# A change to a kernel

A Trainium2 kernel in raw Bass. Each change is traced through the code before it is run; then its result is given, and at the end why.

## The inputs

The reference program's inputs, by name, type and shape:

~~~text
x: float32 [16, 256, 512]
ctx_1024: float32 [16, 256, 512]
mask_Bx1x1xS2_if1: int32 [16, 1, 1, 256]
mask_BxS2_bk0: bool [16, 256]
L0_xattn_Wv: float32 [512, 512]
L0_xattn_bv: float32 [512]
L0_xattn_Wk: float32 [512, 512]
L0_xattn_bk: float32 [512]
L0_xattn_Wq: float32 [512, 512]
L0_xattn_bq: float32 [512]
L0_xattn_Wo: float32 [512, 512]
L0_xattn_bo: float32 [512]
L0_ffn_w_gate: float32 [2048, 512]
L0_ffn_w_up: float32 [2048, 512]
L0_ffn_w_down: float32 [512, 2048]
L1_xattn_ln_g: float32 [512]
L1_xattn_ln_b: float32 [512]
L1_xattn_Wq: float32 [512, 512]
L1_xattn_Wkv: float32 [512, 1024]
L1_xattn_Wo: float32 [512, 512]
L1_ffn_w_gate: float32 [8, 512]
L1_ffn_w1: float32 [8, 512, 256]
L1_ffn_w2: float32 [8, 256, 512]
L1_ffn_w3: float32 [8, 512, 256]
L1_ffn_sw1: float32 [512, 512]
L1_ffn_sw2: float32 [512, 512]
L1_ffn_sw3: float32 [512, 512]
L1_ffn_expert_bias: float32 [8]
~~~

## The kernel

This version passes the check below. Parts that the changes do not touch are left out, as marked.

~~~python
import concourse.bass as bass
from concourse import mybir
from contextlib import ExitStack
F32 = mybir.dt.float32
F32R = mybir.dt.float32r
BF16 = mybir.dt.bfloat16
U32 = mybir.dt.uint32
ALU = mybir.AluOpType
ACT = mybir.ActivationFunctionType
AX = mybir.AxisListType
P = 128
BATCH, SEQ, DIM = 16, 256, 512
# ... lines 13 to 19 left out
def wait_for(engine, semaphore, count):
    if not isinstance(count, int) or count > 0:
        engine.wait_ge(semaphore, count)
def wait_apart(engine, semaphore, count):
    if not isinstance(count, int) or count > 0:
        engine.wait_ge(semaphore, count)
        engine.nop(nofuse=True)
class Element:
    def __init__(self, index, parity, count, group=2):
        self.index, self.par, self.count, self.group = index + parity // group, parity % group, count, group
# ... lines 30 to 36 left out
def run_elements(engine, count, iteration, ahead=2, group=2):
    for par in range(group):
        iteration(Element(0, par, count, group))
    with engine.Fori(1, (count - ahead) // group) as index:
        for par in range(group):
# ... lines 42 to 53 left out
def rows_of(t, el, tiles=QT):
    return t[bass.ts(el.n, tiles * P), :].rearrange("(t p) d -> p t d", p=P)
def attention_phase(nc, tag, heads, x_in, ctx_in, mask_in, mask_value, x_out, w_views, q_bias, k_bias,
# ... lines 57 to 64 left out
    with ExitStack() as ctx:
# ... lines 66 to 74 left out
        ident = sb("ident", [P, P])
# ... lines 76 to 148 left out
        with nc.Block() as block:
# ... lines 150 to 201 left out
            def _(pool):
                clear_semaphores(nc, spent)
                nc.gpsimd.memset(ident[:], 0.0).then_inc(ident_zero, 1)
                nc.gpsimd.memset(neg_half[:], -0.5).then_inc(consts_ready, 1)
                pool.wait_ge(ident_zero, 1)
                nc.gpsimd.affine_select(out=ident[:], in_=ident[:], compare_op=ALU.not_equal, fill=1.0, base=0,
# ... lines 208 to 257 left out
            def _(act):
                def hi_of_weight(name):
# ... lines 260 to 263 left out
                    nc.scalar.activation(w[:, HI].rearrange("p k n -> p (k n)"), stage, ACT.Copy).then_inc(w_hi, 1)
                    if name == "Wq" and normed_twice:
                        act.wait_ge(qbias_mm, 1)
                        nc.scalar.activation(cols[:, BQ], o_bank[:, 0:KC], ACT.Copy).then_inc(cols_ready, 1)
# ... lines 268 to 270 left out
                def hi_of(el, u):
# ... lines 272 to 274 left out
                    if u[0] == "v":
                        nc.scalar.activation(vb[:, el.par, t], src[:], ACT.Copy).then_inc(v_done, 1)
                    elif u[0] == "t":
                        dst = {"c": cT, "x": xnT}[u[1]]
                        nc.scalar.activation(dst[:, HI, :, t * P:(t + 1) * P],
                                             src[:].rearrange("p (k n) -> p k n", k=KC), ACT.Copy) \
                            .then_inc(hi_done, 1)
                    else:
                        dst = {"q": qT, "k": kT}[u[0]]
                        fs, bias = feature_rows(u)
                        if bias is None:
                            nc.scalar.activation(dst[:, el.par, HI, fs[0]:fs[0] + 2].rearrange("p f n -> p (f n)"),
                                                 src[:], ACT.Copy).then_inc(hi_done, 1)
# ... lines 288 to 300 left out
                def probs_out(el, p):
                    h = 2 * p + 1
                    act.wait_ge(pt_done, el.n * heads + h + 1)
                    nc.scalar.activation(pT[:, (h // hpg) % 2, h % hpg].rearrange("p t n -> p (t n)"),
                                         pt_bank[:], ACT.Copy).then_inc(odd_out, 1)
                def attn_hi(el, g):
                    act.wait_ge(pv_done, el.n * GROUPS + g + 1)
                    if v_bias is None:
                        nc.scalar.activation(oT[:, HI, g], o_bank[:, 0:SEQ], ACT.Copy).then_inc(othi_done, 1)
# ... lines 310 to 491 left out
            def _(pe):
# ... lines 493 to 505 left out
                def use(el, u):
# ... lines 507 to 517 left out
                    if u[0] == "t":
# ... lines 519 to 524 left out
                        for k in range(KC):
                            last = nc.tensor.transpose(dst[:, k * P:(k + 1) * P], src[:, k * P:(k + 1) * P], ident[:])
# ... lines 527 to 563 left out
                def transpose_probs(el, h):
# ... lines 565 to 567 left out
                    for kt in range(QT):
                        for t in range(QT):
                            last = nc.tensor.transpose(pt_bank[:, kt * SEQ + t * P:kt * SEQ + (t + 1) * P],
                                                       probs[:, p % ring, m, t, kt * P:(kt + 1) * P], ident[:])
# ... lines 572 to 630 left out
def ternary_ffn_phase(nc, tag, x_in, x_out, w_gate, w_up, w_down, spent=(), tiles=TOK // P):
# ... lines 632 to 637 left out
    with ExitStack() as ctx:
# ... lines 639 to 648 left out
        ident = sb("ident", [P, P], BF16)
# ... lines 650 to 723 left out
        with nc.Block() as block:
# ... lines 725 to 760 left out
            def _(pool):
                clear_semaphores(nc, spent)
                nc.gpsimd.memset(ident[:], 0.0).then_inc(ident_zero, 1)
                nc.gpsimd.memset(ones[:], 1.0).then_inc(consts_ready, 1)
                pool.wait_ge(ident_zero, 1)
                nc.gpsimd.affine_select(out=ident[:], in_=ident[:], compare_op=ALU.not_equal, fill=1.0, base=0,
# ... lines 767 to 818 left out
            def _(act):
# ... lines 820 to 824 left out
                def integers(n):
                    for c in range(SLICES):
                        act.wait_ge(w_rounded, n * SLICES + c + 1)
                        nc.scalar.activation(piece(tern, n, c), piece(raw, n, c), ACT.Copy, bias=-MAGIC) \
# ... lines 829 to 835 left out
                def turned_x(el):
                    act.wait_ge(tx_done, el.n + 1)
                    nc.scalar.activation(xqT[:, el.par].rearrange("p k n -> p (k n)"), tx_bank[:, 0:DIM],
                                         ACT.Copy).then_inc(tx_out, 1)
# ... lines 840 to 847 left out
                def turned_h(el):
                    for m in range(IK // 8):
                        act.wait_ge(th_done, el.n * TH + m + 1)
                        nc.scalar.activation(hqT[:, el.par, 8 * m:8 * m + 8].rearrange("p k n -> p (k n)"),
                                             th_bank[m][:], ACT.Copy).then_inc(th_out, 1)
# ... lines 853 to 954 left out
            def _(pe):
# ... lines 956 to 962 left out
                def turn(m):
                    for i, (n, dst, src) in enumerate(turns):
# ... lines 965 to 969 left out
                        for k, at in enumerate(src):
                            last = nc.tensor.transpose(t_bank[i % 3][:, k * P:(k + 1) * P], tern[:, n, at:at + P],
                                                       ident[:])
# ... lines 973 to 979 left out
                def turn_x(el):
                    pe.wait_ge(xq_ready, el.n + 1)
                    wait_for(pe, tx_out, el.n)
                    for k in range(KC):
                        last = nc.tensor.transpose(tx_bank[:, k * P:(k + 1) * P], xq[:, el.par, k * P:(k + 1) * P], ident[:])
# ... lines 985 to 995 left out
                def turn_h(el):
# ... lines 997 to 1000 left out
                    for m in range(TH):
                        for k in range(8):
                            c = (8 * m + k) * P
                            last = nc.tensor.transpose(th_bank[m][:, k * P:(k + 1) * P], hq[:, el.par, c:c + P], ident[:])
# ... lines 1005 to 1026 left out
def routed_ffn_phase(nc, tag, x_in, out, w_gate, w1, w2, w3, sw1, sw2, sw3, expert_bias, spent=(), tiles=TOK // P):
    EXPERTS, HID = w1.shape[0], w1.shape[2]
    GROUPS = EXPERTS // 2
    PAIRS = EXPERTS * EXPERTS
    HK = HID // P
    NE = tiles * EXPERTS
    with ExitStack() as ctx:
# ... lines 1034 to 1039 left out
        ident = sb("ident", [P, P])
# ... lines 1041 to 1050 left out
        with ExitStack() as shared:
# ... lines 1052 to 1056 left out
            with ExitStack() as stage1:
# ... lines 1058 to 1091 left out
                with nc.Block() as block:
# ... lines 1093 to 1133 left out
                    def _(pool):
                        clear_semaphores(nc, spent)
                        nc.gpsimd.memset(ident[:], 0.0).then_inc(ident_zero, 1)
# ... lines 1137 to 1139 left out
                        nc.gpsimd.affine_select(out=ident[:], in_=ident[:], compare_op=ALU.not_equal, fill=1.0,
# ... lines 1141 to 1162 left out
                    def _(act):
                        for i, (n, k) in enumerate(turns):
                            act.wait_ge(w_turned, i + 1)
                            nc.scalar.activation(sw[n][:, HI, k], w_bank[i % 4][:], ACT.Copy) \
                                .then_inc(w_hi, 1)
                        def hi_x(el):
                            act.wait_ge(tx_done, el.n + 1)
                            nc.scalar.activation(xnT_full[:, el.par], tx_bank[:], ACT.Copy).then_inc(tx_full, 1)
                            nc.scalar.activation(xnT[:, el.par, HI], tx_bank[:], ACT.Copy).then_inc(tx_hi, 1)
# ... lines 1172 to 1175 left out
                        def hi_h(el):
                            act.wait_ge(th_done, el.n + 1)
                            nc.scalar.activation(hidT[:, el.par, HI], th_bank[:], ACT.Copy).then_inc(th_hi, 1)
# ... lines 1179 to 1250 left out
                    def _(pe):
                        pe.wait_ge(ident_ready, 2)
                        pe.wait_ge(gate_loaded, 16)
                        for k in range(KC):
                            last = nc.tensor.transpose(z_bank[:, k * EXPERTS:(k + 1) * EXPERTS],
                                                       raw_gate[0:EXPERTS, k * P:(k + 1) * P],
                                                       ident[0:EXPERTS, 0:EXPERTS])
                        last.then_inc(gate_ready, 1)
                        for i, (n, k) in enumerate(turns):
# ... lines 1260 to 1263 left out
                            for o in range(KC):
                                last = nc.tensor.transpose(w_bank[i % 4][:, o * P:(o + 1) * P],
                                                           raw[:, n, o, k * P:(k + 1) * P], ident[:])
# ... lines 1267 to 1269 left out
                        def turn(bank, src, done):
                            for k in range(KC):
                                last = nc.tensor.transpose(bank[:, k * P:(k + 1) * P], src[:, k * P:(k + 1) * P], ident[:])
# ... lines 1273 to 1322 left out
            with ExitStack() as stage2:
# ... lines 1324 to 1331 left out
                inverse = rsb("inverse", [P, tiles])
                expo = rsb("expo", te)
                prob = rsb("prob", te)
                score = rsb("score", te)
                gscore = rsb("gscore", [P, tiles, GROUPS])
                grank = rsb("grank", [P, tiles, GROUPS])
                gkeep = rsb("gkeep", [P, tiles, GROUPS])
                gdrop = rsb("gdrop", [P, tiles, GROUPS])
                masked = rsb("masked", te)
                group_first = rsb("group_first", [P, tiles, GROUPS * GROUPS])
                expert_first = rsb("expert_first", [P, tiles, PAIRS])
                lower_e = rsb("lower_e", [P, EXPERTS, EXPERTS])
                rank = rsb("rank", te)
                chosen = rsb("chosen", te)
                counts = rsb("counts", [P, EXPERTS])
                before = rsb("before", [P, EXPERTS, EXPERTS])
                run_start = rsb("run_start", [P, EXPERTS])
                run_end = rsb("run_end", [P, EXPERTS])
                past = rsb("past", tc)
                run = rsb("run", [P, tiles, 2])
                row = rsb("row", [P, tiles, 2])
                choice = rsb("choice", tc)
                marked = rsb("marked", tc)
                picked = rsb("picked", tc)
                position = rsb("position", [P, tiles, 2])
                choice_no = rsb("choice_no", [P, 2])
                expert_no = rsb("expert_no", [P, EXPERTS])
                ones = rsb("ones", [P, P])
                bias_row = rsb("bias_row", [P, EXPERTS])
                count_bank = lg_bank[:, NE:]
                table_bank = rbank("table_bank", PAIRS)
                onehot = rsb("onehot", [P, 4, 2, PAIRS], F32R)
                wcol = rsb("wcol", [P, 4, 2])
                onehotT = rsb("onehotT", [PAIRS, 4, 2 * P], F32R)
                act_a = rsb("act_a", [P, 4, 2, HID])
                hrow = rsb("hrow", [P, 4, 2, HID])
                hsplit = rsb("hsplit", [P, 4, 2, 2, HID], F32R)
                hsum = rsb("hsum", [PAIRS, HID])
                hsumT = rsb("hsumT", [P, HK, PAIRS])
                ohT_bank = [rbank(f"ohT{i}", PAIRS) for i in range(2)]
                ab_bank = [[rbank(f"ab{i}{c}") for c in range(2)] for i in range(2)]
                sum_bank = table_bank
                end_bank = lg_bank
                (oh_ready, ohT_done, ohT_out, ab_done, asilu_done, hrow_done, hhi_done, hlo_done, sum_done, hsum_ready, hsumT_done,
                 hsumT_ready, y_done, first_done, first_stored) = [sem(n) for n in (
                     "oh_ready ohT_done ohT_out ab_done asilu_done hrow_done hhi_done hlo_done sum_done hsum_ready hsumT_done "
                     "hsumT_ready y_done first_done first_stored").split()]
                first = [Element(0, n, tiles, 4) for n in range(3)]
                (bias_loaded, shifted, exp_ready, route_step, consts_step, consts_ready, counts_ready, counted,
                 table_done, table_hi, table_lo) = [
                     sem(n) for n in (
                         "bias_loaded shifted exp_ready route_step consts_step route_consts counts_ready counted "
                         "table_done table_hi table_lo").split()]
                with nc.Block() as block:
                    @block.sync
                    def _(sp):
                        sp.dma_start(bias_row[:], expert_bias.rearrange("(a n) -> a n", a=1).broadcast_to([P, EXPERTS])) \
                          .then_inc(bias_loaded, 16)
                        sp.wait_ge(first_done, 1)
                        sp.dma_start(out[0:EXPERTS, :], first_out[:]).then_inc(first_stored, 16)
                        sp.wait_ge(first_stored, 16)
                    @block.gpsimd
                    def _(pool):
                        exact = dict(allow_small_or_imprecise_dtypes=True)
                        nc.gpsimd.memset(group_first[:], 0.0).then_inc(consts_ready, 1)
                        nc.gpsimd.memset(expert_first[:], 0.0).then_inc(consts_ready, 1)
                        nc.gpsimd.memset(lower_e[:], 1.0).then_inc(consts_step, 1)
                        pool.wait_ge(consts_step, 1)
                        nc.gpsimd.affine_select(out=lower_e[:], in_=lower_e[:], compare_op=ALU.is_gt, fill=0.0, base=0,
                                                pattern=[[1, EXPERTS], [-1, EXPERTS]], channel_multiplier=0) \
                            .then_inc(consts_ready, 1)
                        nc.gpsimd.memset(ones[:], 1.0).then_inc(consts_ready, 1)
                        for t, pattern, each in ((position, [[2 * P, tiles], [1, 2]], 2), (choice_no, [[1, 2]], 0),
                                                 (expert_no, [[1, EXPERTS]], 0), (pair_no, [[1, PAIRS]], 0)):
                            nc.gpsimd.iota(t[:], pattern=pattern, base=0, channel_multiplier=each, **exact) \
                                .then_inc(consts_ready, 1)
                    @block.scalar
                    def _(act):
                        act.wait_ge(shifted, 1)
                        nc.scalar.activation(expo[:], expo[:], ACT.Exp).then_inc(exp_ready, 1)
# ... lines 1412 to 1420 stand in the diff
                                act.wait_ge(ab_done, el.n * 2 + c + 1)
                                nc.scalar.activation(act_a[:, el.par, c], ab_bank[el.par % 2][c][:, 0:HID], ACT.Silu,
                                                     scale=wcol[:, el.par, c:c + 1]).then_inc(asilu_done, 1)
                        def hi(el):
                            wait_for(act, sum_done, el.n - 3)
                            for c in range(2):
                                act.wait_ge(hrow_done, el.n * 2 + c + 1)
                                nc.scalar.activation(hsplit[:, el.par, c, HI], hrow[:, el.par, c], ACT.Copy).then_inc(hhi_done, 1)
                        for el in first:
                            ohT(el)
                        silu(first[0])
                        silu(first[1])
                        def iteration(el):
                            hi(el)
                            if el.has(2):
                                silu(el.plus(2))
                            if el.has(3):
                                ohT(el.plus(3))
                        run_elements(act, tiles, iteration, ahead=4, group=4)
                        act.wait_ge(hsumT_done, 1)
                        nc.scalar.activation(hsumT[:].rearrange("p k n -> p (k n)"), end_bank[:, 0:HK * PAIRS], ACT.Copy) \
                            .then_inc(hsumT_ready, 1)
                    @block.vector
                    def _(dve):
                        count = [0]
                        def step(ins):
                            count[0] += 1
                            ins.then_inc(route_step, 1)
                            dve.wait_ge(route_step, count[0])
                        V = nc.vector
                        def over_experts(ap):
                            return ap.unsqueeze(2).broadcast_to([P, ap.shape[1], EXPERTS])
                        def ranks(dst, src, first, n):
                            for d in range(1, n):
                                low, high = src[:, :, 0:n - d], src[:, :, d:n]
                                V.tensor_tensor(first[:, :, d * n:(n - 1) * (n + 1) + 1:n + 1], low, high, ALU.is_ge)
                                last = V.tensor_tensor(first[:, :, d:(n - d - 1) * (n + 1) + d + 1:n + 1], low, high, ALU.is_lt)
                            step(last)
                            step(V.reduce_sum(dst, first.rearrange("p t (a b) -> p t a b", b=n), AX.X))
                        def by_choice(ap):
                            return ap.unsqueeze(2).broadcast_to(tc)
                        lg = lg_bank[:, 0:NE].rearrange("p (t e) -> p t e", e=EXPERTS)
                        step(V.reduce_max(top[:], lg, AX.X))
                        V.tensor_tensor(expo[:], lg, over_experts(top[:]), ALU.subtract).then_inc(shifted, 1)
                        dve.wait_ge(exp_ready, 1)
                        step(V.reduce_sum(total[:], expo[:], AX.X))
                        step(V.reciprocal(inverse[:], total[:]))
                        step(V.tensor_tensor(prob[:], expo[:], over_experts(inverse[:]), ALU.mult))
                        dve.wait_ge(bias_loaded, 16)
                        step(V.tensor_tensor(score[:], prob[:], bias_row[:].unsqueeze(1).broadcast_to(te), ALU.add))
                        halves = score[:].rearrange("p t (g a) -> p t g a", a=2)
                        step(V.tensor_tensor(gscore[:], halves[:, :, :, 0], halves[:, :, :, 1], ALU.add))
                        dve.wait_ge(consts_ready, 8)
                        ranks(grank[:], gscore[:], group_first[:], GROUPS)
                        step(V.tensor_scalar(gkeep[:], grank[:], 1.5, None, ALU.is_lt))
                        step(V.tensor_scalar(gdrop[:], gkeep[:], -1.0, BIG, ALU.add, ALU.mult))
                        mp = masked[:].rearrange("p t (g a) -> p t g a", a=2)
                        for a in range(2):
                            step(V.tensor_tensor(mp[:, :, :, a], halves[:, :, :, a], gkeep[:], ALU.mult))
                            step(V.tensor_tensor(mp[:, :, :, a], mp[:, :, :, a], gdrop[:], ALU.add))
                        ranks(rank[:], masked[:], expert_first[:], EXPERTS)
                        step(V.tensor_scalar(chosen[:], rank[:], 1.5, None, ALU.is_lt))
                        V.reduce_sum(counts[:], chosen[:].rearrange("p t e -> p e t"), AX.X).then_inc(counts_ready, 1)
                        step(V.tensor_tensor(choice[:], by_choice(rank[:]), choice_no[:].unsqueeze(1).unsqueeze(3)
                                             .broadcast_to(tc), ALU.is_equal))
                        V.tensor_tensor(marked[:], choice[:], expert_no[:].unsqueeze(1).unsqueeze(1).broadcast_to(tc),
                                        ALU.mult)
                        step(V.tensor_tensor(picked[:], choice[:], by_choice(prob[:]), ALU.mult))
                        V.reduce_sum(row[:], marked[:], AX.X)
                        step(V.reduce_sum(weight[:], picked[:], AX.X))
                        dve.wait_ge(counted, 1)
                        step(V.tensor_tensor(before[:], count_bank[:, 0:EXPERTS].unsqueeze(1)
                                             .broadcast_to([P, EXPERTS, EXPERTS]), lower_e[:], ALU.mult))
                        step(V.reduce_sum(run_start[:], before[:], AX.X))
                        step(V.tensor_tensor(run_end[:], run_start[:], count_bank[:, 0:EXPERTS], ALU.add))
                        step(V.tensor_tensor(past[:], position[:].unsqueeze(3).broadcast_to(tc),
                                             run_end[:].unsqueeze(1).unsqueeze(1).broadcast_to(tc), ALU.is_ge))
                        step(V.reduce_sum(run[:], past[:], AX.X))
                        step(V.scalar_tensor_tensor(pair[:], run[:], float(EXPERTS), row[:], ALU.mult, ALU.add))
                        dve.wait_ge(table_hi, 1)
                        V.tensor_tensor(table[:, LO], table_bank[:], table[:, HI].bitcast(F32), ALU.subtract) \
                            .then_inc(table_lo, 1)
                        def one_hot(el):
                            wait_for(dve, sum_done, el.n - 3)
                            nc.vector.tensor_copy(wcol[:, el.par], weight[:, bass.ds(el.n, 1)].rearrange("p a c -> p (a c)"))
                            nc.vector.tensor_tensor(onehot[:, el.par], pair_no[:].unsqueeze(1).broadcast_to([P, 2, PAIRS]),
                                                    pair[:, bass.ds(el.n, 1)].rearrange("p a c -> p (a c)").unsqueeze(2)
                                                    .broadcast_to([P, 2, PAIRS]), ALU.is_equal).then_inc(oh_ready, 1)
                        def hidden(el):
                            dve.wait_ge(oh_ready, el.n + 1)
                            wait_for(dve, sum_done, el.n - 3)
                            for c in range(2):
                                dve.wait_ge(asilu_done, el.n * 2 + c + 1)
                                nc.vector.scalar_tensor_tensor(hrow[:, el.par, c], ab_bank[el.par % 2][c][:, HID:2 * HID],
                                                               wcol[:, el.par, c:c + 1], act_a[:, el.par, c],
                                                               ALU.mult, ALU.mult).then_inc(hrow_done, 1)
                        def lo(el):
                            for c in range(2):
                                dve.wait_ge(hhi_done, el.n * 2 + c + 1)
                                nc.vector.tensor_tensor(hsplit[:, el.par, c, LO], hrow[:, el.par, c],
                                                        hsplit[:, el.par, c, HI].bitcast(F32), ALU.subtract).then_inc(hlo_done, 1)
                        for el in first:
                            one_hot(el)
                        hidden(first[0])
                        hidden(first[1])
                        def iteration(el):
                            if el.has(3):
                                one_hot(el.plus(3))
                            lo(el)
                            if el.has(2):
                                hidden(el.plus(2))
                        run_elements(dve, tiles, iteration, ahead=4, group=4)
                        dve.wait_ge(sum_done, tiles)
                        nc.vector.tensor_copy(hsum[:], sum_bank[:, 0:HID]).then_inc(hsum_ready, 1)
                        dve.wait_ge(y_done, 1)
                        nc.vector.tensor_tensor(first_out[:], ab_bank[0][0][0:EXPERTS, :], first_out[:], ALU.add) \
                            .then_inc(first_done, 1)
                    @block.tensor
                    def _(pe):
                        pe.wait_ge(first_ready, 2)
                        pe.wait_ge(experts_loaded, 3 * EXPERTS * 16)
                        for e in range(EXPERTS):
                            if e == EXPERTS - 2:
                                pe.wait_ge(counts_ready, 1)
                                pe.wait_ge(consts_ready, 8)
                                nc.tensor.matmul(count_bank[:, 0:EXPERTS], ones[:], counts[:], start=True, stop=True) \
                                    .then_inc(counted, 1)
                            window = slice(PAIRS - e * EXPERTS, 2 * PAIRS - e * EXPERTS)
                            for k in range(KC):
                                last = nc.tensor.matmul(table_bank[:], xT_first[:, k, window], ew13[:, e, k],
                                                        start=(e == 0 and k == 0), stop=(e == EXPERTS - 1 and k == KC - 1))
# ... lines 1552 to 1566 stand in the diff
                                                            table[:, part], start=(part == HI), stop=(part == LO))
                                last.then_inc(ab_done, 1)
                        def add_up(el):
                            for c in range(2):
                                pe.wait_ge(hlo_done, el.n * 2 + c + 1)
                                for part in (HI, LO):
                                    last = nc.tensor.matmul(
                                        sum_bank[:, 0:HID], onehot[:, el.par, c], hsplit[:, el.par, c, part],
                                        start=((c, part) == (0, HI) and isinstance(el.n, int) and el.n == 0),
                                        stop=((c, part) == (1, LO) and isinstance(el.n, int) and el.n == tiles - 1),
                                        skip_group_check=True)
                            last.then_inc(sum_done, 1)
                        for el in first:
                            turn(el)
                        pick(first[0])
                        pick(first[1])
                        def iteration(el):
                            if el.has(2):
                                pick(el.plus(2))
                            if el.has(3):
                                turn(el.plus(3))
                            add_up(el)
                        run_elements(pe, tiles, iteration, ahead=4, group=4)
                        pe.wait_ge(hsum_ready, 1)
                        for k in range(HK):
                            last = nc.tensor.transpose(end_bank[:, k * PAIRS:(k + 1) * PAIRS], hsum[:, k * P:(k + 1) * P],
                                                       ident[0:PAIRS, 0:PAIRS])
                        last.then_inc(hsumT_done, 1)
                        pe.wait_ge(hsumT_ready, 1)
                        for e in range(EXPERTS):
                            for k in range(HK):
                                last = nc.tensor.matmul(ab_bank[0][0][0:EXPERTS, :], hsumT[:, k, e * EXPERTS:(e + 1) * EXPERTS],
                                                        ew2[:, e, k], start=(e == 0 and k == 0),
                                                        stop=(e == EXPERTS - 1 and k == HK - 1))
                        last.then_inc(y_done, 1)
def decoder_kernel(nc, x, ctx_1024, mask_if, mask_bk, a_wv, a_bv, a_wk, a_bk, a_wq, a_bq, a_wo, a_bo, f_gate, f_up, f_down,
                   c_gain, c_bias, c_wq, c_wkv, c_wo, m_gate, m_w1, m_w2, m_w3, m_sw1, m_sw2, m_sw3, m_bias, out):
    def rows(t):
        return t.rearrange("b s d -> (b s) d")
    def internal(name, shape):
        return nc.dram_tensor(name, shape, F32, kind="Internal").ap()
    x_rows, ctx_rows, out_rows = rows(x), rows(ctx_1024), rows(out)
    x1, x2, x3 = [internal(n, (TOK, DIM)) for n in ("x1", "x2", "x3")]
    spent_a = attention_phase(
        nc, "a", 16, x_rows, ctx_rows, mask_if.rearrange("b o q k -> (b o q) k"), -1e20, x1,
                    (a_wq, a_wk, a_wv, a_wo), a_bq, a_bk, a_bv, a_bo, None, None)
    spent_b = ternary_ffn_phase(nc, "b", x1, x2, f_gate, f_up, f_down, spent=spent_a)
    attention_phase(nc, "c", 8, x2, ctx_rows, mask_bk, -1e30, x3, (c_wq, c_wkv[:, 0:DIM], c_wkv[:, DIM:2 * DIM], c_wo),
                    None, None, None, None, c_gain, c_bias, spent=spent_b)
    routed_ffn_phase(nc, "m", x3, out_rows, m_gate, m_w1, m_w2, m_w3, m_sw1, m_sw2, m_sw3, m_bias)
INPUTS = ["x", "ctx_1024", "mask_Bx1x1xS2_if1", "mask_BxS2_bk0", "L0_xattn_Wv", "L0_xattn_bv", "L0_xattn_Wk",
          "L0_xattn_bk", "L0_xattn_Wq", "L0_xattn_bq", "L0_xattn_Wo", "L0_xattn_bo", "L0_ffn_w_gate", "L0_ffn_w_up",
          "L0_ffn_w_down", "L1_xattn_ln_g", "L1_xattn_ln_b", "L1_xattn_Wq", "L1_xattn_Wkv", "L1_xattn_Wo",
          "L1_ffn_w_gate", "L1_ffn_w1", "L1_ffn_w2", "L1_ffn_w3", "L1_ffn_sw1", "L1_ffn_sw2", "L1_ffn_sw3",
          "L1_ffn_expert_bias"]
def kernel(**inputs):
    import numpy as np
    import concourse.bacc as bacc
    from concourse.bass_utils import run_bass_kernel_spmd
    nc = bacc.Bacc("TRN2", target_bir_lowering=False, num_devices=1)
    arrays, args = {}, []
    for name in INPUTS:
        a = np.ascontiguousarray(inputs[name])
        arrays[f"in_{name}_dram"] = a
        args.append(nc.dram_tensor(f"in_{name}_dram", a.shape, mybir.dt.from_np(a.dtype), kind="ExternalInput").ap())
    args.append(nc.dram_tensor("out_0_dram", (BATCH, SEQ, DIM), F32, kind="ExternalOutput").ap())
    decoder_kernel(nc, *args)
    return run_bass_kernel_spmd(nc, [arrays], core_ids=[0]).results[0]["out_0_dram"]
~~~

## The check

Each version is built for the chip and then run in the instruction-level simulator with its race detector on. The run must end, and the outputs must be finite and agree with the reference within bounds. A version can fail by a data race, a semaphore race, a deadlock, NaN or inf, wrong values, a read of memory that it has not written, or a refusal by the build. The simulator fills memory that was never written with NaN and refuses most reads of bytes that still belong to an earlier tile.

## Change 1, to the kernel above

~~~diff
--- before.py
+++ after.py
@@ -1412,9 +1412,11 @@
                         act.wait_ge(table_done, 1)
                         nc.scalar.activation(table[:, HI], table_bank[:], ACT.Copy).then_inc(table_hi, 1)
                         def ohT(el):
+                            wait_for(act, ab_done, (el.n - 3) * 2)
                             act.wait_ge(ohT_done, el.n + 1)
-                            wait_for(act, ab_done, (el.n - 3) * 2)
-                            nc.scalar.activation(onehotT[:, el.par], ohT_bank[el.par % 2][:, 0:2 * P], ACT.Copy).then_inc(ohT_out, 1)
+                            for c in range(2):
+                                nc.scalar.activation(onehotT[:, el.par, c * P:(c + 1) * P],
+                                                     ohT_bank[el.par % 2][:, c * P:(c + 1) * P], ACT.Copy).then_inc(ohT_out, 1)
                         def silu(el):
                             wait_for(act, hrow_done, (el.n - 3) * 2)
                             for c in range(2):
@@ -1552,15 +1554,15 @@
                         last.then_inc(table_done, 1)
                         def turn(el):
                             wait_apart(pe, oh_ready, el.n + 1)
-                            wait_apart(pe, ohT_out, el.n - 1)
+                            wait_apart(pe, ohT_out, (el.n - 1) * 2)
                             for c in range(2):
                                 last = nc.tensor.transpose(ohT_bank[el.par % 2][:, c * P:(c + 1) * P], onehot[:, el.par, c].bitcast(F32), ident[:])
                             last.then_inc(ohT_done, 1)
                         def pick(el):
-                            pe.wait_ge(ohT_out, el.n + 1)
                             if isinstance(el.n, int) and el.n == 0:
                                 pe.wait_ge(table_lo, 1)
                             for c in range(2):
+                                pe.wait_ge(ohT_out, el.n * 2 + c + 1)
                                 wait_for(pe, hrow_done, el.n * 2 + c - 3)
                                 for part in (HI, LO):
                                     last = nc.tensor.matmul(ab_bank[el.par % 2][c][:], onehotT[:, el.par, c * P:(c + 1) * P],
~~~

### Trace

1. The hunks in order, without judgement.
- `ohT` (scalar queue): `wait_for(act, ab_done, (el.n - 3) * 2)` moves ahead of `act.wait_ge(ohT_done, el.n + 1)`. The one 256-column copy becomes two 128-column copies from `ohT_bank[el.par % 2]` to `onehotT[:, el.par]`, each adding 1 to `ohT_out`.
- `turn` (PE queue): the `ohT_out` count goes from `el.n - 1` to `(el.n - 1) * 2`.
- `pick` (PE queue): the `ohT_out` wait moves inside the `c` loop, with count `el.n * 2 + c + 1`, after the `table_lo` wait and before the `hrow_done` wait.

2. Does every user of `ohT_out` follow the doubled count? Stage 2 is printed apart from gaps covered by the diff. The name appears in the semaphore list, `ohT`, `turn` and `pick` only. ACT is the sole incrementer. `tiles` is 4096/128 = 32, so the last value is 64. Element n produces 2n+1 and then 2n+2.

3. Does `turn` still protect the PSUM bank? Element n writes `ohT_bank[n % 2]`, last read by ACT for n-2. Both copies of n-2 are complete at 2(n-2)+2 = 2(n-1).
- n=0 gives -2 and n=1 gives 0; both are ints and skipped, with no previous user in this loop.
- n=2 waits for 2, both copies of element 0. n=17 waits for 32, through element 15. n=31 waits for 60, through element 29.
The second half is therefore covered, not only the first. While `turn(n)` writes one bank, ACT may still read the other for n-1, as the two-entry list gives them separate tiles.

4. Can `pick` read a half before it is copied? For n=0, c=0 it waits for 1, and c=1 waits for 2. For n=17 these are 35 and 36; for n=31, 63 and 64. Each matmul reads `onehotT[:, el.par, c * P:(c + 1) * P]`, which is exactly the range written by the copy that raises that value. The Trainium skill's PSUM page says that the ScalarE queue is strict FIFO and that an increment attached to an engine instruction fires on its completion, so 2n+1 cannot come from the second copy. No other engine increments it, hence the threshold is unambiguous.

5. While PE runs c=0, ACT may be copying c=1. Is that a new conflict? ACT reads `ohT_bank` in PSUM and writes the other 128 columns of `onehotT`. PE reads the first 128 columns from SBUF and writes `ab_bank[el.par % 2][0]`. The bytes in SBUF are disjoint, and `ab_bank` is a separate PSUM tile from `ohT_bank`. The declarations use the default width for all of them; the earlier code already let ACT copy out one `ohT` bank while PE matmuls wrote `ab_bank`, in the prologue, with `ohT(2)` beside `pick(0)`. The body of `rbank` is left out.

6. Is reuse of the four `onehotT` slots still guarded on both copies? Element n reuses n-4, whose two `ab_done` increments end at 2(n-4)+2 = 2(n-3). n=4 waits for 2, n=17 for 28, n=31 for 56. The wait stands before the loop, so the second copy follows it in the same queue. `ohT_done >= n+1` also precedes both copies, and that increment sits on the second transpose. TensorE matmuls complete in program order, so it covers both halves.

7. Do the swapped waits make a cycle? ACT needs both conditions before the first copy in either order. At start, PE does `turn(0)`, `turn(1)`, then `turn(2)` waiting for `ohT_out >= 2`; ACT's `ohT(0)` needs only `ohT_done >= 1`, so 2 arrives. `pick(0)` then waits for `table_lo`, raised by DVE before `one_hot`, and `turn(0)` already waited for `oh_ready`. In the middle, `iteration(14)` on PE runs `pick(16)` needing 33 and 34, which ACT gave in `iteration(13)` through `ohT(16)`. That one needs `ab_done >= 26`, from `pick(12)`. At the tail, `pick(31)` comes in `iteration(29)`, after `ohT(31)` in ACT's `iteration(28)`. It closes.

8. Are `ab_bank` overwrites still ordered? The `hrow_done` count 2n+c-3 names the product of element n-2, half c: 2(n-2)+c+1. It is untouched, and still before the first matmul of each half.

9. Are operands and waits legal? Each copy reads 64 partitions by 128 fp32 from PSUM and writes F32R into SBUF at a 512-byte multiple; dtypes match the earlier copy. Matmul slices are unchanged. A pair of `ohT_out` and `hrow_done` register waits stood before c=0 already; now c=1 has the same pair. The nop-separated waits in `turn` remain.

10. No fault was found. The riskiest access is the c=0 matmul starting while ACT copies the other half; `pe.wait_ge(ohT_out, el.n * 2 + c + 1)` with disjoint columns closes it, and `(el.n - 1) * 2` closes the bank reuse. The forecast is a pass, with small doubt left to the unseen bank helper and wait lowering.

Verdict before the run: it passes the check (chance of passing: 94 in 100).

### Result

The version passed the check.

## Why change 1 passed

A near version failed with a data race:

~~~text
PsumBankConflict: PSUM bank conflict (core 0): Activation READ(m_ohT0) and the earlier PE WRITE(m_ohT0) both use PSUM bank 2, partitions 0-31, and nothing orders them: the earlier instruction is PE instruction #13738 and engine Activation is only synchronized with PE instructions through #13737.
Prior Instruction I-13819 :  PE Matmult out=[dt.float32@m_ohT0_set+128:[[512, 64], [1, 128]]] in=[dt.float32@m_ident_set:[[128, 128], [1, 128]], dt.float32@m_onehot_set+64:[[512, 128], [1, 64]]] start_tensor_calc=True stop_tensor_calc=True is_transpose=True tile_size=(128, 64) tile_position=(0, 0)  update:S[m_ohT_done]++1
[cut]
~~~

From that version to this one:

~~~diff
--- before.py
+++ after.py
@@ -1414,6 +1414,6 @@
                         def ohT(el):
                             wait_for(act, ab_done, (el.n - 3) * 2)
+                            act.wait_ge(ohT_done, el.n + 1)
                             for c in range(2):
-                                act.wait_ge(ohT_done, el.n * 2 + c + 1)
                                 nc.scalar.activation(onehotT[:, el.par, c * P:(c + 1) * P],
                                                      ohT_bank[el.par % 2][:, c * P:(c + 1) * P], ACT.Copy).then_inc(ohT_out, 1)
@@ -1557,6 +1557,6 @@
                             wait_apart(pe, ohT_out, (el.n - 1) * 2)
                             for c in range(2):
-                                nc.tensor.transpose(ohT_bank[el.par % 2][:, c * P:(c + 1) * P], onehot[:, el.par, c].bitcast(F32), ident[:]) \
-                                    .then_inc(ohT_done, 1)
+                                last = nc.tensor.transpose(ohT_bank[el.par % 2][:, c * P:(c + 1) * P], onehot[:, el.par, c].bitcast(F32), ident[:])
+                            last.then_inc(ohT_done, 1)
                         def pick(el):
                             if isinstance(el.n, int) and el.n == 0:
~~~

The easiest place to break is the now-split copy out of `ohT_bank[el.par % 2]`. The two transposes of one element write different 128-column halves of the same bank, so ACT must not read half 0 while PE still writes half 1.

Two lines keep this right. `last.then_inc(ohT_done, 1)` stands after the `c` loop, so the increment belongs to the second transpose. `act.wait_ge(ohT_done, el.n + 1)` precedes both copies. The Trainium skill's PSUM page says matmuls complete in program order, so this wait covers both halves.

The near version incremented after each transpose and waited for `el.n * 2 + c + 1` per half. Its message names PE instruction #13738, writing `m_ohT0_set+128`, with Activation synchronized only through #13737. Thus #13738 is a half-1 transpose. The ACT read is likely the half-0 copy, though the message prints only `READ(m_ohT0)`.

The columns were disjoint, but the rule goes by bank and partitions: the message names bank 2, partitions 0-31, and the PSUM page says to guard by bank × quadrant, not address.

Splitting the later handoff is safe because `onehotT` is SBUF and each `pick` half waits for its own copy. Bank reuse waits for both copies through `(el.n - 1) * 2`.

The trace in hindsight. The forecast was right. Step 6 decided it: one `ohT_done` on the second transpose precedes both copies. It did not name the bank conflict this prevents, and step 10 ranked the `pick` matmul as riskiest instead.

Step 2 is false in "Stage 2 is printed apart from gaps covered by the diff": a block after `with ExitStack() as stage2:` is also left out and not in the diff. The default width in step 5 agrees with the message: `[[512, 64], [1, 128]]` gives `m_ohT0` rows of 512 elements on 64 partitions, so the `PAIRS` in `rbank(f"ohT{i}", PAIRS)` is a partition count.

The recounted thresholds hold. The pass settles for the simulator the doubts on the unseen bank helper and wait lowering; a chip was not run.

To carry over. When a copy out of PSUM is split into halves of one bank, check that the first read waits for the last TensorE write to that bank and quadrant, or that the later write waits for that read, even though the columns are disjoint; finer waits can then serve the SBUF side.
